# Last diagonal product of the first adjacency pass moved into the second pass, with the last block's row scaling deferred to match

A Trainium2 kernel in raw Bass, reviewed for correctness before it was run.

## The reference

~~~python
import numpy as np
import jax
import jax.numpy as jnp
def _softmax(x, axis=-1):
    return jax.nn.softmax(x, axis=axis)
def _gelu(x):
    return jax.nn.gelu(x, approximate=True)
def _silu(x):
    return jax.nn.silu(x)
def _sigmoid(x):
    return jax.nn.sigmoid(x)
def _layernorm(x, axis=-1, eps=1e-5):
    m = jnp.mean(x, axis=axis, keepdims=True)
    v = jnp.var(x, axis=axis, keepdims=True)
    return (x - m) / jnp.sqrt(v + eps)
def _scatter_add(tgt, idx, src, axis=0):
    return tgt.at[idx].add(src)
def _segment_sum(src, seg, n):
    return jax.ops.segment_sum(src, seg, n)
kernel_name = 'mk_adj_resnorm_d1_adj_128_269211'
def setup_inputs(seed: int = 0):
    np.random.seed(seed)
    _w = jnp.asarray
    def _rec_inputs():
        import jax
        import jax.numpy as jnp
        _gk = jax.random.key(seed)
        x = -9.806e-05 + 1 * jax.random.normal(jax.random.fold_in(_gk, 1), (8192, 128), jnp.float32)
        _a = jax.random.bernoulli(jax.random.fold_in(_gk, 2), 0.00390625, (8192, 8192))
        _a = jnp.logical_or(_a, jnp.eye(8192, dtype=bool))
        _af = _a.astype(jnp.float32)
        _af = _af * jax.random.uniform(jax.random.fold_in(_gk, 3), (8192, 8192), jnp.float32, 0.05, 1)
        adj = _af
        return x, adj
    x, adj = _rec_inputs()
    def _L0_gnn_setup():
        import jax, jax.numpy as jnp
        import numpy as np
        def _lap_mul(A, x):
            d = 1.0 / jnp.sqrt(jnp.sum(A, axis=-1))
            return d[:, None] * (A @ (d[:, None] * x))
        key = jax.random.key(seed)
        k1, k2, k3, k4, k5, k6 = jax.random.split(key, 6)
        N, D_IN, D_OUT = (4096, 128, 128)
        x = jax.random.normal(k1, (N, D_IN), dtype=jnp.float32)
        A = jax.random.uniform(k2, (N, N), dtype=jnp.float32)
        s1 = 1.0 / np.sqrt(D_IN)
        W1 = jax.random.uniform(k3, (D_IN, D_OUT), minval=-s1, maxval=s1, dtype=jnp.float32)
        b1 = jax.random.uniform(k4, (D_OUT,), minval=-s1, maxval=s1, dtype=jnp.float32)
        W2 = jax.random.uniform(k5, (D_IN, D_OUT), minval=-s1, maxval=s1, dtype=jnp.float32)
        b2 = jax.random.uniform(k6, (D_OUT,), minval=-s1, maxval=s1, dtype=jnp.float32)
        return {'x': x, 'A': A, 'W1': W1, 'b1': b1, 'W2': W2, 'b2': b2, 'sigma': 1, 'k': 4}
    _L0_gnn_all = _L0_gnn_setup()
    _L0_gnn_in = {k: v for k, v in _L0_gnn_all.items() if k in ('W1', 'b1', 'W2', 'b2', )}
    del _L0_gnn_all
    return {
        "x": x,
        "adj": adj,
        "L0_gnn_W1": _L0_gnn_in["W1"],
        "L0_gnn_b1": _L0_gnn_in["b1"],
        "L0_gnn_W2": _L0_gnn_in["W2"],
        "L0_gnn_b2": _L0_gnn_in["b2"],
    }
def reference(x, adj, L0_gnn_W1, L0_gnn_b1, L0_gnn_W2, L0_gnn_b2):
    import jax
    import jax.numpy as jnp
    def _L0_gnn_ref(x, A, W1, b1, W2, b2, sigma, k):
        import jax, jax.numpy as jnp
        import numpy as np
        def _lap_mul(A, x):
            d = 1.0 / jnp.sqrt(jnp.sum(A, axis=-1))
            return d[:, None] * (A @ (d[:, None] * x))
        z = _lap_mul(A, x) @ W1 + b1
        z = jax.nn.leaky_relu(z, negative_slope=0.1)
        sq = jnp.sum(z * z, axis=-1)
        d2 = sq[:, None] + sq[None, :] - 2.0 * (z @ z.T)
        d2 = jnp.maximum(d2, 0.0)
        S = jnp.sqrt(d2 + 1e-10)
        S = jnp.exp(-S / (2.0 * sigma))
        order = jnp.argsort(-S, axis=-1)
        ranks = jnp.argsort(order, axis=-1)
        S = jnp.where(ranks < k, S, 0.0)
        A2 = S + A
        out = _lap_mul(A2, x) @ W2 + b2
        return out
    x = _layernorm(x + _L0_gnn_ref(x, adj, L0_gnn_W1, L0_gnn_b1, L0_gnn_W2, L0_gnn_b2, 1, 4), axis=-1)
    return x
_drawn_inputs = setup_inputs
def setup_inputs(seed=0):
    import zlib
    import numpy as np
    out = dict(_drawn_inputs(seed))
    spreads = {}
    factors = {}
    for name, (base, spread) in spreads.items():
        noise = np.random.default_rng([zlib.crc32(name.encode()), seed]).standard_normal(out[name].shape)
        drawn = base * np.exp(spread * noise) if base else spread * noise
        out[name] = jnp.asarray(drawn.astype(out[name].dtype))
    for name, factor in factors.items():
        out[name] = (out[name] * factor).astype(out[name].dtype)
    return out
~~~

## The kernel before

This version passed the check below.

Parts that the change does not touch are left out, as marked.

~~~python
import itertools
import numpy as np
import concourse.bass as bass
from concourse import mybir
from contextlib import ExitStack
F32 = mybir.dt.float32
F32R = mybir.dt.float32r
U32 = mybir.dt.uint32
ALU = mybir.AluOpType
ACT = mybir.ActivationFunctionType
AX = mybir.AxisListType.X
N, D, P = 8192, 128, 128
T = N // P
BC = 512
B = N // BC
TB = BC // P
KNN, TOP = 4, 8
GT = 8
G = T // GT
HB = 9
EC = 2 * BC
NE = N // EC
SQH = B // 2
SLOTS_A, SLOTS_B = 14, 4
SLOTS_2, SLOTS_X = 6, 2
SLOTS_Y = {16: 2 * B // 4, 17: 3 * B // 4}
STREAM_END = 12
ORDER_2 = (B - 1, B - 2, 0) + tuple(range(1, B - 2))
PUT_OFF = (B - 2, B - 1)
YB = 7
DEFER = (0, 1, 2, 3, 4, 4, 3, 2, 2, 1, 0, 0, 0, 0, 0, 0)
AHEAD = 3
RAW_T = 6
BY_POOL = 2
LIGHTS, HEAVIES = range(HB), range(HB, B)
LAST = (G - 1) * GT // TB
FIN = (0, 1, 2, 9, 3, 10, 4, 11, 5, 12, 6, 7, 13, 8, 14, 15)
FIN_AT = (27, 33, 39, 46, 52, 58, 65, 71, 77, 84, 90, 96, 103, 109, 116, 129)
SLOT = TB * BC
PT = 2
PIECE = PT * BC
PIECES = GT // PT
RAW, SPLIT = 3, 2
LN_EPS, D2_EPS, SLOPE = 1e-5, 1e-10, 0.1
C_ID, C_WIN = 0, P
WIN = P + 2 * (SQH - 1)
C_E = C_WIN + WIN
C_MASK = C_E + SQH * P
C_ALL = C_MASK + 2
def constants():
    c = np.zeros((P, C_ALL), np.float32)
    c[:, C_ID:C_ID + P] = np.eye(P)
    c[:, C_WIN + 2 * (SQH - 1):C_WIN + 2 * SQH] = -0.5
    for k in range(SQH):
        c[2 * k:2 * k + 2, C_E + k * P:C_E + (k + 1) * P] = 1.0
    c[0::2, C_MASK] = 1.0
    c[1::2, C_MASK + 1] = 1.0
    return c
def held(b):
    return range(b - DEFER[b], b)
def plan_ab():
    loads, products, closed = [], [], {}
    for b in range(B):
        keep = [q for q in range(b + 1, B) if b in held(q)]
        low = list(range(b))
        high = [q for q in range(b + 1, B) if q not in keep]
        order = []
        while low or high:
            more_high = len(high) * (len(order) + 1) > 0 and len(high) >= len(low)
            order.append((high if more_high else low).pop(0))
        order += keep[::-1] + [b]
        loads.append(order)
    for b in range(B):
        on_arrival = [q for q in loads[b] if q < b and not (b in PUT_OFF and q)]
        ahead = sum(q < b - 1 and q in on_arrival for q in loads[b][:AHEAD + 1])
        late = [] if b == 0 else [(b - 1, b - 1)] + [(r, b - 1) for r in reversed(held(b - 1))]
        products.append([(b, q) for q in on_arrival[:ahead]] + late + [(b, q) for q in on_arrival[ahead:]])
    products.append([(B - 1, B - 1)] + [(r, B - 1) for r in held(B - 1)])
    two = [(b, q) for b in ORDER_2 for q in range(1, b) if b in PUT_OFF]
    two += [(b, q) for b in ORDER_2 for q in range(b + 1, B) if b not in held(q)]
    two.sort(key=lambda bq: ORDER_2.index(bq[0]))
    return loads, products, two
def plan_tail():
    quads = [(HB, h) for h in range(LAST)]
    quads += [(b, h) for b in LIGHTS for h in range(LAST, B)]
    quads += [(HB, h) for h in range(LAST, B)]
    quads += [(b, h) for b in HEAVIES[1:] for h in range(B)]
    return quads
def build(nc, x, at, W1, b1, W2, b2, consts, out, xs_dram, xh_dram, xl_dram, acc_dram):
    loads, products, two = plan_ab()
    one = [(b, q) for b in range(B) for q in loads[b]]
    n_one = len(one)
    tail = plan_tail()
    load_at = {bq: n for n, bq in enumerate(one)}
    flat = [bq for part_ in products for bq in part_]
    prod_at = {bq: n + 1 for n, bq in enumerate(flat)}
    closed = {b: max(prod_at[bq] for bq in flat if bq[0] == b) for b in range(B)}
    def left(n):
        b, q = one[n]
        if (b, q) not in prod_at:
            return n + 2
        return n + 3 if q < b else B * (q + 1) + AHEAD + 4
    n_slots = SLOTS_A + SLOTS_X + len(SLOTS_Y)
    slot_of, turn_of, before_of, now = [], [], [], [None] * n_slots
    uses = [0] * n_slots
    def next_slot(n, may):
        def free_at(k):
            if now[k] is None:
                return n_one + SLOTS_B + 1 if SLOTS_A <= k < SLOTS_A + SLOTS_X else -1
            return left(now[k]) if now[k] < n_one else now[k] + 3
        return min((free_at(k), k) for k in may)[1]
    for n in range(n_one + len(two)):
        if n < n_one - STREAM_END:
            k = next_slot(n, [*range(SLOTS_A), *(k for k, b in SLOTS_Y.items() if left(n) <= B * (b + 1))])
        elif n < n_one:
            k = next_slot(n, range(SLOTS_2))
        else:
            k = next_slot(n, [*range(SLOTS_B), *range(SLOTS_A, SLOTS_A + SLOTS_X)])
        slot_of.append(k)
        before_of.append(now[k])
        uses[k] += 1
        turn_of.append(16 * uses[k])
        now[k] = n
    last_in = {}
# ... lines 125 to 127 left out
    with ctx:
# ... lines 129 to 135 left out
        def sem(name):
            return ctx.enter_context(nc.semaphore(name))
# ... lines 138 to 151 left out
        ones = sb("ones", [P, 1])
        rowsum = sb("rowsum", [P, T])
        dsc = sb("dsc", [P, T])
        sq = sb("sq", [P, T])
        d2s = sb("d2s", [P, T])
        sval_t = sb("sval_t", [P, T * KNN])
        tiny = sb("tiny", [P, 5, GT])
        xs = R1[:, 0:N].rearrange("p (t d) -> p t d", d=D)
        cache = sb("cache", [P, SLOTS_A - SLOTS_2, TB, BC], at=top_of["zh"])
# ... lines 161 to 210 left out
        for name, where in (("raw_sq", top_of["sqn"]), ("raw_z", top_of["zl"] + 3 * SLOT * 4),
                            ("raw_ring", top_of["ring"] + 3 * SLOT * 4)):
            raw_t.append(sb(name, [P, TB, BC], at=where)[:, :, :])
        def low_tile(t):
            return xsl[:, t] if t < (G - 2) * GT else xsh[:, t + GT]
        ah_t = [sb(f"ah_t{k}", [P, TB, BC], F32R, at=top_of["ring"] + k * SLOT * 4) for k in range(2)]
        al_t = [sb("al_t0", [P, TB, BC], F32R, at=top_of["ring"] + 2 * SLOT * 4),
# ... lines 218 to 235 left out
        PS = ctx.enter_context(nc.psum_tensor("PS", [P, 8, BC], F32))
# ... lines 237 to 244 left out
        prod1 = sem("prod1")
        sums_read = sem("sums_read")
        root_ok = sem("root_ok")
        xs_ok = sem("xs_ok")
        y_saved = sem("y_saved")
        prod2 = sem("prod2")
        xh_ok = sem("xh_ok")
        xl_ok = sem("xl_ok")
        rnd_2 = sem("rnd_2")
        al_ok = sem("al_ok")
# ... lines 255 to 324 left out
        def bcast(ap, n):
            return ap.unsqueeze(len(ap.shape)).to_broadcast(list(ap.shape) + [n])
        def newton(link, r, root, y0, a, y1):
            link(nc.vector.reciprocal(y0, root))
# ... lines 329 to 331 left out
            link(nc.vector.tensor_tensor(y1, y0, a, ALU.mult))
        blocks2 = list(ORDER_2)
        ends = list(itertools.accumulate(sum(r == b for r, q in two) for b in blocks2))
        halves = range(1, B)
        last_quad = {}
        def free_of_stage_1(eng, k):
            m = last_in[k]
            eng.wait_ge(rows_added, (B - 1) * (m // B) + max(m % B, 1))
            if one[m] in prod_at:
                eng.wait_ge(prod1, prod_at[one[m]])
        for n, (b, q) in enumerate(two):
            last_quad[b] = n + 1
        CHA, CHN, CHB = 2, 2, 8
# ... lines 345 to 350 left out
        plain = [h >= LAST for b, h in tail]
        halved = [u for u in range(len(tail)) if not plain[u]]
        place_of = {u: n for n, u in enumerate(halved)}
        def wait_rest(eng, u):
            if place_of[u] < BY_POOL:
                eng.wait_ge(al_pool, place_of[u] + 1)
            else:
                eng.wait_ge(al_dve, place_of[u] - BY_POOL + 1)
        def wait_halves_free(eng, u):
            if place_of[u] >= 2:
                eng.wait_ge(prod_t, halved[place_of[u] - 2] + 1)
        def wait_yf(eng, f):
            if FIN[f] in LIGHTS:
                eng.wait_ge(yf_light, n_light[f])
            else:
                eng.wait_ge(yf_heavy, n_heavy[f])
        LATE, GAP, NP = 2, 4, HB * PIECES
        early, late = (HB - LATE) * PIECES, LATE * PIECES
        turn = [[[] for _ in range(NE)] for _ in range(GT)]
        for k in range(late):
            at_k = (2 * k + 1) * NE // late
            turn[at_k // NE][at_k % NE].append((2, early + k))
        for k in range(early):
            at_k = 2 * NE + GAP + ((k + 1) * ((GT - 2) * NE - GAP) - 1) // early
            turn[at_k // NE][at_k % NE].append((1, k))
        turn_last = [[[bk for bk in cell if bk[0] == 2] for cell in row] for row in turn]
        for k in range(NP):
            at_k = 2 * NE + GAP + ((k + 1) * ((GT - 2) * NE - GAP) - 1) // NP
            turn_last[at_k // NE][at_k % NE].append((1, k))
        def is_last(g):
            return isinstance(g, int) and g == G - 1
        def pieces_at(g, j, c):
            table = turn_last if isinstance(g, int) and g == G - 1 else turn
            return [(back, k) for back, k in table[j][c] if not isinstance(g, int) or g >= back]
        def has_next(g, back, k):
            return not (isinstance(g, int) and g == G - 1 and back == 1 and k == NP - 1)
        @block.sync
        def _(sp):
# ... lines 389 to 395 left out
            sp.dma_start(b2r[:, :], b2.partition_broadcast(P)).then_inc(s_const, 16)
            for n, (b, q) in enumerate(one + two):
                m = before_of[n]
                if m is not None and m >= n_one:
                    sp.wait_ge(al_ok, m - n_one + 1)
                elif m is None and SLOTS_A <= slot_of[n] < SLOTS_A + SLOTS_X:
                    sp.wait_ge(prod1, len(flat))
                    sp.wait_ge(xl_ok, len(halves))
                elif m is not None:
                    sp.wait_ge(rows_added, (B - 1) * (m // B) + max(m % B, 1))
# ... lines 406 to 408 left out
                if n < n_one and n % B == B // 2:
                    tiles = slice(n // B * TB, (n // B + 1) * TB)
                    sp.dma_start(xs[:, tiles], x[:, tiles]).then_inc(s_x[n // B], 16)
            sp.wait_ge(prod2, len(two))
            sp.wait_ge(y_ok, B)
            sp.dma_start(xg, x[:, 0:GT]).then_inc(s_xn, 16)
# ... lines 415 to 442 left out
            def load_xs(g):
                low = g if g < G - 2 else G - 1
                sp.dma_start(xsh[:, g * GT:(g + 1) * GT].bitcast(F32), xh_dram[g]).then_inc(s_xs[g >= 2], 16)
                dst = (xsl if g < G - 2 else xsh)[:, low * GT:(low + 1) * GT].bitcast(F32)
                sp.dma_start(dst, xl_dram[g]).then_inc(s_xs[g >= 2], 16)
            sp.wait_ge(s_split, 32 * (G - 1))
# ... lines 449 to 457 left out
                load_xs(g)
            sp.wait_ge(prodb, NP * (G - 1))
            load_t(5)
            for u in range(RAW_T, len(tail)):
                load_t(u)
                if u == LAST - 2:
                    sp.wait_ge(s_acc, 16 * HB * (G - 1))
                    sp.dma_start(acc.rearrange("p (b c) -> p b c", c=BC), acc_dram.rearrange("b p c -> p b c"))\
                      .then_inc(s_acc_in, 16)
        @block.tensor
        def _(pe):
            pe.wait_ge(const_ok, 1)
            started = [0] * B
            def product(b, q):
                n = load_at[b, q]
                first = started[b] == 0
                started[b] += 1
                pe.wait_ge(ld_a[slot_of[n]], turn_of[n])
                pe.wait_ge(xs_ok, q + 1)
                if first and b >= YB:
                    pe.wait_ge(y_saved, b - YB + 1)
                for k in range(TB):
                    i = pe.matmul(PS[:, b % YB], xs[:, q * TB + k], slots_a[slot_of[n]][:, k],
                                  start=first and k == 0, stop=prod_at[b, q] == closed[b] and k == TB - 1)
                i.then_inc(prod1, 1)
            for b in range(B):
                for r, q in products[b]:
                    product(r, q)
                pe.wait_ge(part_ok, b + 1)
                if b >= 1:
                    pe.wait_ge(sums_read, b)
                for j in range(TB):
                    i = pe.matmul(PS[:, YB, j:j + 1], part[:, j * P:(j + 1) * P], ones[:, :], start=True, stop=True)
                i.then_inc(summed, 1)
            for r, q in products[B]:
                product(r, q)
            def z_raw(pi):
                b = blocks2[pi]
                pe.wait_ge(y_ok, pi + 1)
                if pi >= 1:
                    pe.wait_ge(zn_ok, pi)
                for j in range(TB):
                    i = pe.matmul(PS[:, 4, j * P:(j + 1) * P], y[:, j * P:(j + 1) * P], w1[:, :],
                                  start=True, stop=True)
                i.then_inc(zraw, 1)
            def z_transposed(pi):
                pe.wait_ge(zn_ok, pi + 1)
                if pi >= 1:
                    pe.wait_ge(zl_ok, pi)
                    pe.wait_ge(z2_ok, pi)
                for j in range(TB):
                    i = pe.transpose(PS[:, 5, j * P:(j + 1) * P], zn[:, j], ident[:, :])
                i.then_inc(zt, 1)
            def squares(pi):
                b = blocks2[pi]
                k = b % SQH
                pe.wait_ge(z2_ok, pi + 1)
                pe.matmul(PS[:, 6 + b // SQH], window[:, 2 * (SQH - 1 - k):2 * (SQH - 1 - k) + P], z2,
                          start=b in (0, B - 1), stop=b in (SQH - 1, B - 3)).then_inc(sqs, 1)
            pe.wait_ge(y_saved, B - 2)
            pe.wait_ge(sums_read, B)
            n = 0
            for pi, b in enumerate(blocks2):
                if pi >= 2:
                    pe.wait_ge(y_ok, pi - 1)
                qs = [q for r, q in two if r == b]
                for q in qs:
                    pe.wait_ge(xl_ok, q)
                    pe.wait_ge(rnd_2, n + 1)
                    for k in range(TB):
                        pe.matmul(PS[:, 2 + pi % 2], half_of_xs(0, q)[:, k], ah_2[n % 2][:, k],
                                  start=q == qs[0] and k == 0, stop=False)
                        pe.matmul(PS[:, 2 + pi % 2], half_of_xs(1, q)[:, k], ah_2[n % 2][:, k],
                                  start=False, stop=False)
                    pe.wait_ge(al_ok, n + 1)
                    for k in range(TB):
                        i = pe.matmul(PS[:, 2 + pi % 2], half_of_xs(0, q)[:, k], al_2[n % 2][:, k],
                                      start=False, stop=q == qs[-1] and k == TB - 1)
                    i.then_inc(prod2, 1)
                    n += 1
                if pi >= 1:
                    z_raw(pi - 1)
                if pi >= 2:
                    z_transposed(pi - 2)
                if pi >= 3:
                    squares(pi - 3)
            def scores(g, j, c, first):
                par = j % 2
                if c == 0:
                    pe.wait_ge(st_ok, 2 * (GT * g + j) + 2)
                if first and j == 0 and c % (NE // 2) == 0:
                    pe.wait_ge(sqn_ok, 1 + c // (NE // 2))
                if first and j == 0:
                    pe.wait_ge(z2_ok, min(B, 2 * c + 4))
                    pe.wait_ge(zl_ok, min(B, 2 * c + 4))
# ... lines 553 to 568 left out
            def squares_row(i):
                if i < 2:
                    pe.wait_ge(copied, NE - 1 + i)
                else:
                    pe.wait_ge(sq_row_ok, i - 1)
                for h in range(2):
# ... lines 575 to 627 left out
            def quad(u):
                b, h = tail[u]
                light = b in LIGHTS
                bank = PS[:, 2 + b % 2] if light else PS[:, (b - HB) % 2]
                first, last = h == (LAST if light else 0), h == B - 1
                if first and light and b >= 2:
                    pe.wait_ge(light_ok, b - 1)
                if first and not light and b >= HB + 2:
                    pe.wait_ge(yf_heavy, b - HB - 1)
                if plain[u]:
# ... lines 638 to 643 left out
                    return
                pe.wait_ge(*((s_xs[0], 64) if h < 4 else (s_xs[1], 32 * (G - 3))))
                n = place_of[u]
                pe.wait_ge(rnd_t, n + 1)
# ... lines 648 to 655 left out
            def gathered(f):
                light = FIN[f] in LIGHTS
                bank = PS[:, 4 + f % 2] if light else PS[:, (FIN[f] - HB) % 2]
                if f >= 2:
                    wait_yf(pe, f - 2)
                pe.wait_ge(gs_ok, f + 1)
                for j in range(TB):
                    i = pe.matmul(bank[:, j * P:(j + 1) * P], gs[f % 2][:, j], ident[:, :],
                                  start=light, stop=True, skip_group_check=True)
                i.then_inc(u_ok, 1)
            def times_w2(f):
                wait_yf(pe, f)
                if f >= 2:
                    pe.wait_ge(var_ok, f - 1)
                for j in range(TB):
                    i = pe.matmul(PS[:, 6 + f % 2, j * P:(j + 1) * P], yf[f % 2][:, j * P:(j + 1) * P], w2[:, :],
                                  start=True, stop=True)
                i.then_inc(v_ok, 1)
            for u in range(len(tail)):
                quad(u)
                for f in range(B):
                    if u == FIN_AT[f]:
                        gathered(f)
                    if u == FIN_AT[f] + 2:
                        times_w2(f)
            times_w2(B - 1)
        @block.scalar
        def _(act):
            saved = 0
            def high_half(q):
                act.wait_ge(xs_ok, q + 1)
                if q < B - 2:
                    free_of_stage_1(act, SLOTS_2 + q // TB)
                else:
                    act.wait_ge(part_ok, B)
                act.activation(half_of_xs(0, q), xs[:, q * TB:(q + 1) * TB], ACT.Copy).then_inc(xh_ok, 1)
            for b in range(B):
                if b == B - 1:
                    for q in halves[:-1]:
                        high_half(q)
                act.wait_ge(sums_read, b + 1)
                act.activation(tiny[:, 0, 0:TB], rowsum[:, b * TB:(b + 1) * TB], ACT.Sqrt).then_inc(root_ok, 1)
                if b == B - 1:
                    high_half(B - 1)
                while saved < B and all(q <= b for r, q in flat if r == saved):
                    act.wait_ge(prod1, closed[saved])
                    for k, first in SLOTS_Y.items():
                        if first == saved:
                            free_of_stage_1(act, k)
                    act.activation(R2[:, saved * BC:(saved + 1) * BC], PS[:, saved % YB], ACT.Copy)\
                       .then_inc(y_saved, 1)
                    saved += 1
                if b < B - 1:
                    act.wait_ge(xs_ok, b + 1)
            def z_squares(pi):
                b = blocks2[pi]
                act.wait_ge(zn_ok, pi + 1)
                for j in range(TB):
                    if pi + j:
                        act.wait_ge(sq_ok, TB * pi + j)
                    act.activation(junk, zn[:, j], ACT.Square,
                                   accum_out=sq[:, b * TB + j:b * TB + j + 1]).then_inc(sq_ok, 1)
            def z_split(pi):
                b = blocks2[pi]
                act.wait_ge(zt, pi + 1)
                act.activation(zh[:, b * BC:(b + 1) * BC], PS[:, 5], ACT.Copy)
                if pi >= 1:
                    act.wait_ge(sqs, pi)
                act.activation(z2, PS[:, 5], ACT.Square).then_inc(z2_ok, 1)
            def round_2(n):
                act.wait_ge(ld_a[slot_of[n_one + n]], turn_of[n_one + n])
                if n < 2:
                    free_of_stage_1(act, SLOTS_B + n)
                else:
                    act.wait_ge(prod2, n - 1)
                act.activation(ah_2[n % 2][:, :, :], slots_a[slot_of[n_one + n]], ACT.Copy).then_inc(rnd_2, 1)
            for n in range(len(two)):
                round_2(n)
                for pi in range(B):
                    if pi >= 2 and n == min(ends[pi] + 1, len(two) - 1):
                        z_split(pi - 2)
                    if pi >= 1 and n == min(ends[pi] + 2, len(two) - 1):
                        z_squares(pi - 1)
            def s_of_distances(g):
                act.wait_ge(dist_ok, g + 1)
                act.activation(dist, dist, ACT.Sqrt).then_inc(act3, 1)
                act.wait_ge(act3, g + 1)
                act.activation(near, dist, ACT.Exp, scale=-0.5).then_inc(near_ok, 1)
            def root_of_sums(g):
                act.wait_ge(r2_ok, g + 1)
                act.activation(tiny[:, 1], tiny[:, 0], ACT.Sqrt).then_inc(root2_ok, 1)
            def round_piece(g, k):
                turns = (NP // RAW) * g + k // RAW + 1
                n, k = NP * g + k, k % NP
                act.wait_ge(ld_b[k % RAW], 16 * turns)
                if not (isinstance(g, int) and n < SPLIT):
                    act.wait_ge(prodb, n - SPLIT + 1)
                act.activation(ah[:, k % SPLIT], raw[k % RAW], ACT.Copy).then_inc(rounded, 1)
            def flush_unit(g, ib):
                act.wait_ge(prodb, PIECES * (HB * g + ib + 1))
                if not (isinstance(g, int) and g == 0 and ib == 0):
                    act.wait_ge(s_acc, 16 * (HB * g + ib))
                act.activation(flush, PS[:, 4 + ib % 3], ACT.Copy).then_inc(flushed, 1)
            def copy_squares(i):
                act.wait_ge(y_ok, B)
                act.wait_ge(sq_rows, i + 1)
                act.activation(sq_row[:, i * EC:(i + 1) * EC],
                               PS[:, 2 * (i % 2):2 * (i % 2) + 2].rearrange("p b c -> p (b c)"),
                               ACT.Copy).then_inc(sq_row_ok, 1)
            def seed(i):
                act.activation(PS[:, 0:2].rearrange("p b c -> p (b c)"), sq_row[:, i * EC:(i + 1) * EC],
                               ACT.Copy).then_inc(seeded, 1)
            def group_act(g):
                first = isinstance(g, int) and g == 0
                for j in range(GT):
                    for c in range(NE):
                        if c == 0 and not (first and j < 2):
                            act.wait_ge(placed, GT * g + j - 1)
                        if c == 0 and first and j == 0:
                            act.wait_ge(prod2, len(two))
                            act.wait_ge(xl_ok, len(halves))
                        if c == 0 and first and j == 1:
                            act.wait_ge(sqs, B)
# ... lines 779 to 799 left out
                        for back, k in pieces_at(g, j, c):
                            if has_next(g, back, k):
                                round_piece(g - back, k + 1)
                            if k % PIECES == 0 and not (isinstance(g, int) and g == back and k == 0):
                                flush_unit(*((g - back, k // PIECES - 1) if k else (g - back - 1, HB - 1)))
            group_act(0)
            round_piece(0, 0)
# ... lines 807 to 832 left out
            def root_var(f):
                act.wait_ge(var_ok, f + 1)
                act.activation(rstd[f % 2], mv[f % 2][:, :, 1], ACT.Sqrt).then_inc(std_ok, 1)
            def store(f):
                act.wait_ge(out_ok, f + 1)
                act.dma_start(out[:, FIN[f] * TB:(FIN[f] + 1) * TB], res[f % 2]).then_inc(s_out[f % 2], 16)
            for u in range(len(tail)):
                if not plain[u]:
                    round_t(u)
# ... lines 842 to 863 left out
        def _(pool):
# ... lines 865 to 871 left out
            def add_unit(g, ib):
                pool.wait_ge(flushed, HB * g + ib + 1)
                hold(pool)
                if is_first(g):
                    pool.dma_start(acc_dram[ib], flush).then_inc(s_acc, 16)
                else:
                    pool.dma_start(acc_dram[ib], flush, accum_op=ALU.add).then_inc(s_acc, 16)
            def rest_of_piece(g, k):
# ... lines 880 to 883 left out
            def scale_xg(g):
# ... lines 885 to 887 left out
                hold(pool)
                pool.tensor_tensor(xg, xg, bcast(tiny[:, 4], D), ALU.mult).then_inc(xg_scaled, 1)
            def high_of_xg(g):
                if not is_first(g):
# ... lines 892 to 901 left out
            def group_pool(g):
                first = isinstance(g, int) and g == 0
                for j in range(GT):
# ... lines 905 to 908 left out
                    for c in range(NE):
# ... lines 910 to 915 left out
                        for back, k in pieces_at(g, j, c):
                            if has_next(g, back, k):
                                rest_of_piece(g - back, k + 1)
                            if k % PIECES == 0 and not (isinstance(g, int) and g == back and k == 0):
                                add_unit(*((g - back, k // PIECES - 1) if k else (g - back - 1, HB - 1)))
            pool.wait_ge(z2_ok, 2 + GT // TB)
            pool.wait_ge(zl_ok, 2 + GT // TB)
# ... lines 923 to 951 left out
        def _(v):
# ... lines 953 to 958 left out
            def add_quad(b, i):
                n = B * b + i
                if i == 1:
                    v.wait_ge(ld_a[slot_of[n - 1]], turn_of[n - 1])
                else:
                    v.wait_ge(rows_added, (B - 1) * b + i - 1)
                v.wait_ge(ld_a[slot_of[n]], turn_of[n])
                other = slots_a[slot_of[n - 1]] if i == 1 else total.rearrange("p (k c) -> p k c", c=BC)
                v.tensor_tensor(total.rearrange("p (k c) -> p k c", c=BC), other, slots_a[slot_of[n]], ALU.add)\
                 .then_inc(rows_added, 1)
            def add_tiles(b):
                v.wait_ge(rows_added, (B - 1) * (b + 1))
                link(v.tensor_tensor(half, total[:, 0:2 * BC], total[:, 2 * BC:4 * BC], ALU.add))
                v.tensor_tensor(part, half[:, 0:BC], half[:, BC:2 * BC], ALU.add).then_inc(part_ok, 1)
            def read_sums(b):
                v.wait_ge(summed, b + 1)
                v.tensor_copy(rowsum[:, b * TB:(b + 1) * TB], PS[:, YB, 0:TB]).then_inc(sums_read, 1)
            def scale_xs(b):
                cols = slice(b * TB, (b + 1) * TB)
                v.wait_ge(sums_read, b + 1)
                v.wait_ge(root_ok, b + 1)
                newton(link, rowsum[:, cols], tiny[:, 0, 0:TB], tiny[:, 1, 0:TB], tiny[:, 2, 0:TB], dsc[:, cols])
                v.wait_ge(s_x[b], 16)
                v.tensor_tensor(xs[:, cols], xs[:, cols], bcast(dsc[:, cols], D), ALU.mult).then_inc(xs_ok, 1)
            for b in range(B):
                for i in range(1, B):
                    add_quad(b, i)
                    if b >= 1 and i == 1:
                        read_sums(b - 1)
                    if b >= 1 and i == 2:
                        scale_xs(b - 1)
                add_tiles(b)
            def low_half(q):
                v.wait_ge(xh_ok, q)
                if q < B - 2:
                    free_of_stage_1(v, SLOTS_2 + B // TB + q // TB)
                v.tensor_tensor(half_of_xs(1, q), xs[:, q * TB:(q + 1) * TB], half_of_xs(0, q).bitcast(F32),
                                ALU.subtract).then_inc(xl_ok, 1)
            for q in halves[:-1]:
                low_half(q)
            read_sums(B - 1)
            scale_xs(B - 1)
            low_half(B - 1)
            def make_y(pi):
                b = blocks2[pi]
                v.wait_ge(y_saved, b + 1)
                if pi >= 1:
                    v.wait_ge(zraw, pi)
                cols = R2[:, b * BC:(b + 1) * BC]
                v.wait_ge(prod2, last_quad[b])
                v.tensor_tensor(y, cols, PS[:, 2 + pi % 2], ALU.add).then_inc(y_ok, 1)
            def make_z(pi):
                b = blocks2[pi]
                v.wait_ge(zraw, pi + 1)
                if pi >= 1:
                    v.wait_ge(zt, pi)
                    v.wait_ge(sq_ok, TB * pi)
                for j in range(TB):
                    t = b * TB + j
                    i = v.scalar_tensor_tensor(zn[:, j], PS[:, 4, j * P:(j + 1) * P], dsc[:, t:t + 1], b1r[:, :],
                                               ALU.mult, ALU.add)
                link(i)
                v.scalar_tensor_tensor(zn, zn, SLOPE, zn, ALU.mult, ALU.max).then_inc(zn_ok, 1)
            def make_zl(pi):
                b = blocks2[pi]
                cols = slice(b * BC, (b + 1) * BC)
                v.wait_ge(z2_ok, pi + 1)
                v.tensor_tensor(zl[:, cols], PS[:, 5], zh[:, cols].bitcast(F32), ALU.subtract).then_inc(zl_ok, 1)
            def rest_2(n):
                v.wait_ge(rnd_2, n + 1)
                if n < 2:
                    v.wait_ge(prod1, len(flat))
                else:
                    v.wait_ge(prod2, n - 1)
                v.tensor_tensor(al_2[n % 2][:, :, :], slots_a[slot_of[n_one + n]], ah_2[n % 2][:, :, :].bitcast(F32),
                                ALU.subtract).then_inc(al_ok, 1)
            def squares_split(h):
                v.wait_ge(sqs, SQH + 2 if h == 0 else B)
                link(v.tensor_copy(sqn[:, h], PS[:, 6 + h]))
                link(v.tensor_tensor(spare, PS[:, 6 + h], sqn[:, h].bitcast(F32), ALU.subtract))
                link(v.tensor_scalar(spare, spare, masks[:, 1:2], None, ALU.mult))
                link(v.scalar_tensor_tensor(sqn[:, h], sqn[:, h].bitcast(F32), masks[:, 0:1], spare, ALU.mult, ALU.add))
                v.sem_inc(sqn_ok, 1)
            for n in range(len(two)):
                rest_2(n)
                for pi in range(B):
                    if n == min(ends[pi] + 1, len(two) - 1):
                        make_y(pi)
                        if pi >= 1:
                            make_z(pi - 1)
                        if pi >= 2:
                            make_zl(pi - 2)
                        if blocks2[pi] == B - 5:
                            squares_split(0)
            make_z(B - 1)
            make_zl(B - 2)
            make_zl(B - 1)
            squares_split(1)
            K3 = GT + CHA + CHB
            def base3(g):
                return K3 * g - (0 if is_first(g) else CHA + CHB)
            def find(g, j):
                before = 0 if is_first(g) else CHA if j == 0 else CHA + CHB
                between = 0 if is_first(g) or j else CHN
                v.wait_ge(copied, NE * (GT * g + j + 1))
                hold(v)
                v.max(top[:, j], score[j % 2]).then_inc(dve3, 1)
                v.wait_ge(dve3, base3(g) + before + j + 1)
                hold(v)
                if between:
                    near_sums(g - 1, Link(v, dve3, base3(g) + CHA + 1))
                    hold(v)
                v.max_index(place[:, j], top[:, j], score[j % 2]).then_inc(placed, 1)
            def chain_a(g):
                lk = Link(v, dve3, base3(g + 1))
                v.wait_ge(placed, GT * (g + 1))
                lk(v.tensor_scalar(dist, top[:, :, 0:KNN], -2.0, None, ALU.mult))
                lk(v.tensor_tensor(dist, dist, bcast(sq[:, bass.ds(g * GT, GT)], KNN), ALU.add))
                assert lk.n == CHA
                v.tensor_scalar(dist, dist, 0.0, D2_EPS, ALU.max, ALU.add).then_inc(dist_ok, 1)
# ... lines 1079 to 1087 left out
            def near_sums(g, lk):
                tiles = bass.ds(g * GT, GT)
                v.wait_ge(near_ok, g + 1)
                lk(v.tensor_reduce(tiny[:, 2], near, AX, ALU.add))
                v.tensor_tensor(tiny[:, 0], tiny[:, 2], rowsum[:, tiles], ALU.add).then_inc(r2_ok, 1)
                v.wait_ge(r2_ok, g + 1)
                hold(v)
                lk(v.tensor_copy(sval[:, tiles], near))
            def scale_of_rows(g, lk):
                tiles, d2g = bass.ds(g * GT, GT), tiny[:, 4]
                v.wait_ge(root2_ok, g + 1)
                if not is_first(g):
                    hold(v)
                    v.wait_ge(xg_ok, g)
                newton(lk, tiny[:, 0], tiny[:, 1], tiny[:, 3], tiny[:, 2], d2g)
                hold(v)
                lk(v.tensor_copy(d2s[:, tiles], d2g))
            def scale_last_xg(g):
                v.wait_ge(s_xn, 16 * (g + 1))
                v.tensor_tensor(xg, xg, bcast(tiny[:, 4], D), ALU.mult).then_inc(xg_ok, 1)
            def group_dve(g):
                if not is_first(g):
# ... lines 1110 to 1173 left out
            lk = Link(v, dve3, base3(G) + CHA)
            for u in range(BY_POOL, len(tail)):
                if u == BY_POOL + 1:
                    near_sums(G - 1, lk)
# ... lines 1178 to 1202 left out
def kernel(x, adj, L0_gnn_W1, L0_gnn_b1, L0_gnn_W2, L0_gnn_b2):
# ... lines 1204 to 1214 left out
    ins = {k: nc.dram_tensor(k, a.shape, F32, kind="ExternalInput").ap() for k, a in arrays.items()}
    out = nc.dram_tensor("out", (P, T, D), F32, kind="ExternalOutput").ap()
    xs_dram = nc.dram_tensor("xs_dram", (N, D), F32, kind="Internal").ap()
    xh_dram, xl_dram = (nc.dram_tensor(n, (G, P, GT, D), F32, kind="Internal").ap() for n in ("xh_dram", "xl_dram"))
    acc_dram = nc.dram_tensor("acc_dram", (HB, P, BC), F32, kind="Internal").ap()
# ... lines 1220 to 1223 left out
~~~

## The change

At the end of the first pass, TensorE, ScalarE and VectorE all wait for the last row sums, their root, the scaled rows and product (15,15) before the second pass begins. The change puts (15,15) at the end of block 15's list in `two`, so TensorE can start on blocks whose rows are already split. The root, scaling and splitting of block 15 run after the first two second-pass tiles have been rounded. The bank wait moves to `squares`, and `rest_2` gains a wait for the halves already made.

~~~diff
--- before.py
+++ after.py
@@ -74,10 +74,9 @@
         on_arrival = [q for q in loads[b] if q < b and not (b in PUT_OFF and q)]
         ahead = sum(q < b - 1 and q in on_arrival for q in loads[b][:AHEAD + 1])
         late = [] if b == 0 else [(b - 1, b - 1)] + [(r, b - 1) for r in reversed(held(b - 1))]
         products.append([(b, q) for q in on_arrival[:ahead]] + late + [(b, q) for q in on_arrival[ahead:]])
-    products.append([(B - 1, B - 1)] + [(r, B - 1) for r in held(B - 1)])
-    two = [(b, q) for b in ORDER_2 for q in range(1, b) if b in PUT_OFF]
+    two = [(b, q) for b in ORDER_2 for q in range(1, b + (b == B - 1)) if b in PUT_OFF]
     two += [(b, q) for b in ORDER_2 for q in range(b + 1, B) if b not in held(q)]
     two.sort(key=lambda bq: ORDER_2.index(bq[0]))
     return loads, products, two
 def plan_tail():
@@ -488,10 +487,8 @@
                     pe.wait_ge(sums_read, b)
                 for j in range(TB):
                     i = pe.matmul(PS[:, YB, j:j + 1], part[:, j * P:(j + 1) * P], ones[:, :], start=True, stop=True)
                 i.then_inc(summed, 1)
-            for r, q in products[B]:
-                product(r, q)
             def z_raw(pi):
                 b = blocks2[pi]
                 pe.wait_ge(y_ok, pi + 1)
                 if pi >= 1:
@@ -511,12 +508,12 @@
             def squares(pi):
                 b = blocks2[pi]
                 k = b % SQH
                 pe.wait_ge(z2_ok, pi + 1)
+                pe.wait_ge(sums_read, B)
                 pe.matmul(PS[:, 6 + b // SQH], window[:, 2 * (SQH - 1 - k):2 * (SQH - 1 - k) + P], z2,
                           start=b in (0, B - 1), stop=b in (SQH - 1, B - 3)).then_inc(sqs, 1)
             pe.wait_ge(y_saved, B - 2)
-            pe.wait_ge(sums_read, B)
             n = 0
             for pi, b in enumerate(blocks2):
                 if pi >= 2:
                     pe.wait_ge(y_ok, pi - 1)
@@ -688,16 +685,17 @@
                     free_of_stage_1(act, SLOTS_2 + q // TB)
                 else:
                     act.wait_ge(part_ok, B)
                 act.activation(half_of_xs(0, q), xs[:, q * TB:(q + 1) * TB], ACT.Copy).then_inc(xh_ok, 1)
+            def root_of_block(b):
+                act.wait_ge(sums_read, b + 1)
+                act.activation(tiny[:, 0, 0:TB], rowsum[:, b * TB:(b + 1) * TB], ACT.Sqrt).then_inc(root_ok, 1)
             for b in range(B):
                 if b == B - 1:
                     for q in halves[:-1]:
                         high_half(q)
-                act.wait_ge(sums_read, b + 1)
-                act.activation(tiny[:, 0, 0:TB], rowsum[:, b * TB:(b + 1) * TB], ACT.Sqrt).then_inc(root_ok, 1)
-                if b == B - 1:
-                    high_half(B - 1)
+                else:
+                    root_of_block(b)
                 while saved < B and all(q <= b for r, q in flat if r == saved):
                     act.wait_ge(prod1, closed[saved])
                     for k, first in SLOTS_Y.items():
                         if first == saved:
@@ -730,8 +728,11 @@
                     act.wait_ge(prod2, n - 1)
                 act.activation(ah_2[n % 2][:, :, :], slots_a[slot_of[n_one + n]], ACT.Copy).then_inc(rnd_2, 1)
             for n in range(len(two)):
                 round_2(n)
+                if n == 1:
+                    root_of_block(B - 1)
+                    high_half(B - 1)
                 for pi in range(B):
                     if pi >= 2 and n == min(ends[pi] + 1, len(two) - 1):
                         z_split(pi - 2)
                     if pi >= 1 and n == min(ends[pi] + 2, len(two) - 1):
@@ -995,11 +996,8 @@
                 v.tensor_tensor(half_of_xs(1, q), xs[:, q * TB:(q + 1) * TB], half_of_xs(0, q).bitcast(F32),
                                 ALU.subtract).then_inc(xl_ok, 1)
             for q in halves[:-1]:
                 low_half(q)
-            read_sums(B - 1)
-            scale_xs(B - 1)
-            low_half(B - 1)
             def make_y(pi):
                 b = blocks2[pi]
                 v.wait_ge(y_saved, b + 1)
                 if pi >= 1:
@@ -1026,8 +1024,9 @@
                 v.tensor_tensor(zl[:, cols], PS[:, 5], zh[:, cols].bitcast(F32), ALU.subtract).then_inc(zl_ok, 1)
             def rest_2(n):
                 v.wait_ge(rnd_2, n + 1)
                 if n < 2:
+                    v.wait_ge(xl_ok, len(halves) - 1)
                     v.wait_ge(prod1, len(flat))
                 else:
                     v.wait_ge(prod2, n - 1)
                 v.tensor_tensor(al_2[n % 2][:, :, :], slots_a[slot_of[n_one + n]], ah_2[n % 2][:, :, :].bitcast(F32),
@@ -1040,8 +1039,12 @@
                 link(v.scalar_tensor_tensor(sqn[:, h], sqn[:, h].bitcast(F32), masks[:, 0:1], spare, ALU.mult, ALU.add))
                 v.sem_inc(sqn_ok, 1)
             for n in range(len(two)):
                 rest_2(n)
+                if n == 1:
+                    read_sums(B - 1)
+                    scale_xs(B - 1)
+                    low_half(B - 1)
                 for pi in range(B):
                     if n == min(ends[pi] + 1, len(two) - 1):
                         make_y(pi)
                         if pi >= 1:
~~~

## The check

The check is the build for the chip, then a run in the instruction-level simulator with its race detector on. The run must end, and the outputs must be finite and agree with the reference within bounds. The ways it can end:

A. it passes
B. a data race: two accesses to the same memory (SBUF, PSUM or DRAM) that nothing orders, a PSUM bank conflict among them
C. a semaphore race: a wait that different increments can meet, or an increment or clear that is not ordered with a wait and can change what the wait sees
D. deadlock or hang: instructions wait on each other for ever, whether the build finds the cycle, the simulator stops, or the run times out
E. NaN or inf turns up in an output or on the way
F. wrong values: finite, but they differ from the reference by more than the check allows
G. a read of memory that was never written or still holds another tile's data, or an access out of bounds
H. the build refuses the kernel: no space, an operand or instruction that the hardware rules do not allow, or a check of the builder such as low-precision accumulation
I. the chip stops the program with an error

## The review, before the run

**Coverage of products.** `held(15)` is empty, so the removed list was only (15,15). The new `range(1, b + (b == B - 1))` gives block 15 the list q = 1..15, and block 14 keeps 1..13 plus 15. `flat` falls from 131 to 130 and `two` rises from 125 to 126. Together they are 256, so every pair appears once. `products[15]` is now (15,0), (14,14), so `closed[15]` is 129 and `closed[14]` is 130.

**PSUM groups.** (15,0) opens and stops its own group in bank 1. (14,14) closes bank 0. Block 15 then accumulates q = 1..15 in bank 2, with start at q = 1 and stop at q = 15. `make_y` adds that to the saved part after `y_saved` 16.

**Saving y.** The test `all(q <= b ...)` now admits block 15 in ScalarE's b = 14 trip, right after block 14. It waits on `prod1` 130, then 129. Both come from TensorE's b = 15 products, which need `xs_ok` 15. That needs `root_of_block(14)`, which ScalarE issued earlier in the same trip, so there is no cycle. `SLOTS_Y` slot 17 was already cleared at block 12.

**Bank 7.** VectorE may now read the last sums while TensorE runs the second pass in banks 2 and 3. The only later TensorE writer of bank 7 in this phase is `squares`, which now waits `sums_read` 16. Banks 2 to 6 are covered by `y_saved` 14.

**Deadlock walk.**
- ScalarE does `round_2(0)` and `round_2(1)`, then waits for `sums_read` 16.
- VectorE does `rest_2(0)` and `rest_2(1)`, needing `rnd_2` 2, `xl_ok` 14 and `prod1` 130, then `read_sums(15)`.
- `summed` 16 is issued by TensorE before its second pass.
- The chain root, scale, `high_half(15)`, `low_half(15)` then alternates between the two engines without needing TensorE.
- TensorE first needs `xl_ok` 15 at n = 14, and `rnd_2` 3 at n = 2, after the chain.

**Loads.** `left(255)` becomes 257, so loads 256..259 take slots 0..3. Loads 260..262 reuse the slots of 256..258. The first extra slot comes at 263, where sync waits `xl_ok` 15. The chain needs only loads 256 and 257. Slot assignments below n = 256 do not change.

**Slot of (15,15).** It is read only by the row adds now. Its reuse wait is `rows_added` 15·15+15 = 240, exactly the total. Sync's own test `if one[m] in prod_at` drops the `prod1` wait correctly, since TensorE no longer reads it there.

**Least trusted place: `al_2`.** Its address is in omitted lines. The `prod1, len(flat)` wait suggests it lies over `xs`; the extra slots, guarded by `prod1` and `xl_ok` 15, appear to lie there too. `rest_2(0)` and `rest_2(1)` now write it before block 15 of `xs` is scaled and split. Overlap with block 15 would be a race or corrupted rows.

The evidence is against overlap. The earlier version issued `low_half(15)` and then `rest_2` with no wait on that last read, which fits `al_2` missing block 15. The new `xl_ok, len(halves) - 1` replaces exactly the ordering of blocks 1..14 that the scaling chain used to supply. Through `xh_ok` it also covers ScalarE's reads of those blocks. Block 0 is read only by stage-1 products, covered by `prod1` 130. Two tiles plus two extra slots fill the 32 KiB of `xs`, consistent with `al_2` in the lower half.

**Other buffers.** The halves of block 15 still follow `part_ok` 16. `tiny` is free after `scale_xs(14)`. `dsc` for block 15 is ready before `make_z(0)`, well past n = 16. `s_x[15]` is loaded at n = 248.

**Semaphores.** `sums_read`, `root_ok`, `xs_ok`, `xh_ok` and `xl_ok` keep one incrementing engine each and reach 16, 16, 16, 15 and 15.

**Numerics.** (15,15) moves from fp32 to the three-term split used by every other second-pass product, so the error is of the same size.

Chances: A 78%, B 9%, C 1%, D 4%, E 1%, F 4%, G 1%, H 1%, I 1%.

Forecast: A.

## The result

The version passed the check. It also gave the right result on a Trainium2 chip.

## An earlier try

An earlier version of this change failed with a data race:

~~~text
RaceCondition: Single-core race (core 0)
WRITE(al_20_79) without proper synchronization with prior op READ(R1_49) which is DVE instruction #380, but this WRITE is only synchronized with DVE instructions through #379.
Prior Instruction I-16714 : DVE TensorTensor wait:S[rows_added]>=217 out=[dt.float32r@xsl_76_set+512:[[8192, 128], [1, 512]]] in=[dt.float32@R1_49_set+512:[[16384, 128], [1, 512]], dt.float32@xsh_75_set+512:[[8192, 128], [1, 512]]] op=AluOpType.subtract  update:S[xl_ok]++1
Current Instruction I-16755 : DVE TensorTensor wait:S[prod1]>=130 out=[dt.float32r@al_20_79_set:[[2048, 128], [1, 2048]]] in=[dt.float32@ring_51_set+4096:[[8192, 128], [1, 2048]], dt.float32@ah_20_77_set:[[2048, 128], [1, 2048]]] op=AluOpType.subtract  update:S[al_ok]++1
~~~

From that version to this one:

~~~diff
--- before.py
+++ after.py
@@ -503,22 +503,22 @@
                     pe.wait_ge(zl_ok, pi)
                     pe.wait_ge(z2_ok, pi)
                 for j in range(TB):
                     i = pe.transpose(PS[:, 5, j * P:(j + 1) * P], zn[:, j], ident[:, :])
                 i.then_inc(zt, 1)
             def squares(pi):
                 b = blocks2[pi]
                 k = b % SQH
                 pe.wait_ge(z2_ok, pi + 1)
+                pe.wait_ge(sums_read, B)
                 pe.matmul(PS[:, 6 + b // SQH], window[:, 2 * (SQH - 1 - k):2 * (SQH - 1 - k) + P], z2,
                           start=b in (0, B - 1), stop=b in (SQH - 1, B - 3)).then_inc(sqs, 1)
             pe.wait_ge(y_saved, B - 2)
-            pe.wait_ge(sums_read, B)
             n = 0
             for pi, b in enumerate(blocks2):
                 if pi >= 2:
                     pe.wait_ge(y_ok, pi - 1)
                 qs = [q for r, q in two if r == b]
                 for q in qs:
                     pe.wait_ge(xl_ok, q)
                     pe.wait_ge(rnd_2, n + 1)
                     for k in range(TB):
@@ -1019,18 +1019,19 @@
                 v.scalar_tensor_tensor(zn, zn, SLOPE, zn, ALU.mult, ALU.max).then_inc(zn_ok, 1)
             def make_zl(pi):
                 b = blocks2[pi]
                 cols = slice(b * BC, (b + 1) * BC)
                 v.wait_ge(z2_ok, pi + 1)
                 v.tensor_tensor(zl[:, cols], PS[:, 5], zh[:, cols].bitcast(F32), ALU.subtract).then_inc(zl_ok, 1)
             def rest_2(n):
                 v.wait_ge(rnd_2, n + 1)
                 if n < 2:
+                    v.wait_ge(xl_ok, len(halves) - 1)
                     v.wait_ge(prod1, len(flat))
                 else:
                     v.wait_ge(prod2, n - 1)
                 v.tensor_tensor(al_2[n % 2][:, :, :], slots_a[slot_of[n_one + n]], ah_2[n % 2][:, :, :].bitcast(F32),
                                 ALU.subtract).then_inc(al_ok, 1)
             def squares_split(h):
                 v.wait_ge(sqs, SQH + 2 if h == 0 else B)
                 link(v.tensor_copy(sqn[:, h], PS[:, 6 + h]))
                 link(v.tensor_tensor(spare, PS[:, 6 + h], sqn[:, h].bitcast(F32), ALU.subtract))
~~~

## Which parts matter

Each of these was run through the same check:

- the change without its part at lines 492 to 515 (from `for r, q in products[B]:`) of the kernel before: was refused by the build ("IndexError: list index out of range /   line 1224, in kernel: build(nc, **ins, out=out, xs_dram=xs_dram, xh_dram=xh_dram, xl_dram=xl_dram, acc_dram=acc_dram) /   line 466, in build: @block.tensor")
- the change without its part at lines 696 to 699 (from `act.wait_ge(sums_read, b + 1)`) of the kernel before: deadlocked ("DeadlockException: Deadlock detected! / simulate(): machine quiescent with 30 timeline(s) still parked — deadlock: /   core 0 I-10824: parked on SemWait { wait: SyncWait { sync_type: semaphore, id: 141, ant_name: Some("sums_read"), wait_mode: sem_ge_imm, wait_value: Some(16), wait_reg: None }, receive_overhead_ns: 8 }")

## Why

**The write of `al_2` over `xs`.** This was the riskiest place, and the earlier try shows it. Its race report sets a write of `al_20` against a VectorE subtract reading `R1` at `+512`, 512 elements wide. A block of `xs` is TB·D = 512 elements, so that read is block 1, in `low_half(1)`. Its `rows_added` wait of 217 = 15·14 + 7 fits the slot wait in `free_of_stage_1`. So `al_2[0]` covers at least part of block 1 of `xs`.

Before the change, `read_sums(B - 1)`, `scale_xs(B - 1)` and `low_half(B - 1)` stood between the first 14 `low_half` calls and `rest_2(0)`. Their waits, for example `v.wait_ge(sums_read, b + 1)`, showed VectorE that its own earlier work had completed. Moving them behind `rest_2(1)` took that away. `prod1` at 130 counts TensorE's products, none of which waits for `low_half`.

The report says the write was synchronized only through instruction 379, with the read at 380. That fits 379 being the last `part` add: `low_half(14)` waits `xh_ok` 14, and `high_half(14)` waits `part_ok` 16.

The repair is `v.wait_ge(xl_ok, len(halves) - 1)`, the value 14, which the calls for q = 1..14 reach. A smaller value would leave later `low_half` reads without a wait, which matters wherever `al_2` covers their blocks (not run). The earlier try also kept `sums_read` as an up-front TensorE wait. That wait does not order VectorE against itself, so the `xl_ok` line explains the repair, though it was not run alone.

**Block 15 of `xs`.** It is scaled and split after `rest_2(0)` and `rest_2(1)` have written. This is safe only if those writes miss block 15. The address of `al_2` is not printed; the clean run and right values are the evidence.

**The two engines' order.** The chain sits behind item n = 1 on both: `root_of_block(B - 1)` and `high_half(B - 1)` on ScalarE, the three calls on VectorE. Leaving ScalarE's old lines 696 to 699 deadlocked on `sums_read` 16:

- ScalarE's wait stands in the b = 15 trip of the first loop, before `round_2(0)`.
- `read_sums(15)`, which would meet it, stands after `rest_2(1)` on VectorE.
- `rest_2(0)` waits for `rnd_2` 1 from `round_2(0)`.

So ScalarE waits for VectorE and VectorE for ScalarE. In the finished version ScalarE issues both roundings first, and the rest of the chain needs no second-pass product from TensorE.

**The product itself.** (15,15) leaves `products` and enters `two` through `range(1, b + (b == B - 1))`. `products` then has 16 lists, and keeping the TensorE part with `products[B]` was refused with an IndexError. The 130 in the race report's wait agrees with `len(flat)`. Block 15's group in `two` now stops at q = 15, because `stop` uses `qs[-1]`.

**Bank 7.** `squares` now has `pe.wait_ge(sums_read, B)`. The order seems to exist already: TensorE waits `xl_ok` 15 for (15,15) before any `squares`, and that follows `read_sums(15)`. No run removes this wait alone.

The evidence does not settle which other waits are spare, nor the numerical margin.

## On a chip

A simulator pass leaves open whether the hardware keeps the same order under its own timing; here the chip run also gave the right result. The Trainium skill's VectorE page (DVE perf modes) measures that program order on that engine does not by itself make a read after a write safe, but the case here is a write after a read, which that page does not measure. One right run on a chip does not cover every timing.

## The review in hindsight

The forecast was right. The deciding step was naming `al_2` as the least trusted place and seeing that `xl_ok, len(halves) - 1` "replaces exactly the ordering of blocks 1..14 that the scaling chain used to supply". The earlier try's race is that very ordering missing, on block 1.

The deadlock walk was also right. It put both roundings ahead of the chain on ScalarE, which is the order that the run with lines 696 to 699 kept breaks.

The overlap of `al_2` with `xs` was inferred from the old waits, since the address is in left-out lines; the race report confirms it for block 1. The claim that block 15 is missed was argued from the old version, where `rest_2` followed `low_half(15)` without a wait on it. The clean run agrees.

## What to carry to other kernels

When a chain of instructions is moved later on its engine, list what its waits proved for the instructions that used to follow it. A buffer laid over an older one may have relied on them even when reader and writer share an engine, and the race detector counts that pair unless a wait or an explicit drain covers it. When one engine's half of an exchange moves, move the other engine's half to a matching place, and check that neither now waits before the signal the other needs first.
